# A change to a kernel

A Trainium2 kernel in raw Bass. Each change is traced through the code before it is run; then its result is given, and at the end why.

## The inputs

From the reference program:

~~~python
kernel_name = 'mk_flamingo_gated_d2_seqx_r8_337f64'
~~~

The reference program's inputs, by name, type and shape:

~~~text
x: float32 [16, 64, 512]
ctx_4096: float32 [16, 64, 512]
mask_BxSxS2_ff0: float32 [16, 64, 64]
g_xattn: float32 [2]
g_ffn: float32 [2]
L0_xattn_Wq: float32 [64, 64]
L0_xattn_bq: float32 [64]
L0_xattn_Wk: float32 [64, 64]
L0_xattn_bk: float32 [64]
L0_xattn_Wv: float32 [64, 64]
L0_xattn_bv: float32 [64]
L0_ffn_weight: float32 [512, 512]
L0_ffn_bias: float32 [512]
L0_ffn_centroids: float32 [64, 512]
L0_ffn_assignments: int32 [512]
L1_xattn_wq: float32 [512, 4096]
L1_xattn_wk: float32 [512, 1024]
L1_xattn_wv: float32 [512, 1024]
L1_xattn_wo: float32 [4096, 512]
L1_ffn_w_gate: float32 [256, 512]
L1_ffn_s_wgate: float32 [256]
L1_ffn_w_up: float32 [256, 512]
L1_ffn_s_wup: float32 [256]
L1_ffn_w_down: float32 [512, 256]
L1_ffn_s_wdown: float32 [512]
L1_ffn_inv_gate: float32 [512]
L1_ffn_inv_up: float32 [512]
L1_ffn_inv_inter: float32 [256]
~~~

## The kernel

This version passes the check below. Parts that the changes do not touch are left out, as marked.

~~~python
from contextlib import ExitStack
import numpy as np
import concourse.bass as bass
from concourse import mybir
F32 = mybir.dt.float32
F32R = mybir.dt.float32r
BF16 = mybir.dt.bfloat16
I32 = mybir.dt.int32
ALU = mybir.AluOpType
ACT = mybir.ActivationFunctionType
AX = mybir.AxisListType
P = 128
B, S, D = 16, 64, 512
TOKENS = B * S
TILES = TOKENS // P
# ... lines 16 to 21 stand in the diff
GH = HEADS // KV_HEADS
INNER = 256
# ... lines 24 to 26 left out
def row_sums(nc, dve, c, t, s_sum, s_mv, n):
    nc.vector.bn_stats(c["bn6"][:, t, :], c["x_sb"][:, t, :]).then_inc(s_sum, 1)
    dve.wait_ge(s_sum, n + 1)
    nc.vector.bn_aggr(c["mv"][:, t, :], c["bn6"][:, t, :]).then_inc(s_mv, 1)
def variance_eps(nc, c, s_var):
    nc.vector.tensor_scalar(c["veps"][:, :], c["mv"][:, :, 1], LN_EPS, None, ALU.add).then_inc(s_var, 1)
def inverse_deviation(nc, pool, c, s_var, s_rstd):
    pool.wait_ge(s_var, 1)
    nc.gpsimd.tensor_tensor(c["rstd"][:, :, 0], c["veps"][:, :], c["mhalf"][:, :], ALU.pow)\
      .then_inc(s_rstd, 1)
# ... lines 37 to 42 stand in the diff
        def bank(name):
            return ctx.enter_context(nc.psum_tensor(name, [P, 512], F32))
        def sem(name):
            return ctx.enter_context(nc.semaphore(name))
# ... lines 47 to 52 left out
        xn = sb("xn0", [P, D])
# ... lines 54 to 66 left out
        TP = [bank("TP0"), bank("TP1")]
        OB = bank("OB")
        s_x = [sem(f"x{t}_loaded") for t in range(TILES)]
        s_wq, s_wv, s_par, s_ctx = sem("w_qk_loaded"), sem("w_v_loaded"), sem("params_loaded"), sem("ctx_loaded")
        s_zero = sem("weights_zeroed")
        s_tg = sem("gates_ready")
        s_sum, s_mv, s_var, s_rstd = sem("sums_ready"), sem("mean_var_ready"), sem("var_ready"), sem("rstd_ready")
        s_wqk, s_chi, s_clo = sem("w_qk_split"), sem("ctx_hi_ready"), sem("ctx_lo_ready")
        s_xn = sem("xn_ready")
        s_qk, qk_hi, qk_free = sem("qk_done"), sem("qk_hi_ready"), sem("qk_free")
        s_v, s_vsb = sem("v_done"), sem("v_ready")
        s_r = sem("r_done")
# ... lines 79 to 84 stand in the diff
        VALUE = 6
        block = ctx.enter_context(nc.Block())
        @block.sync
        def _(sp):
            ctx_b = d["ctx"].rearrange("(t b p) n -> t p b n", b=2, p=S)
            def load_ctx(t):
                for h in range(2):
                    sp.dma_start(ctx_two[S * h:S * h + S, :, :], ctx_b[t, :, :, :]).then_inc(s_ctx, 16)
            load_ctx(0)
            for t in range(TILES):
                sp.dma_start(x_sb[:, t, :], d["x"][P * t:P * t + P, :]).then_inc(s_x[t], 16)
# ... lines 96 to 104 left out
        def _(act):
# ... lines 106 to 124 left out
            def tile(t, behind, ahead):
                for u in range(8):
                    act.wait_ge(s_max, 8 * t + u + 1)
                    nc.scalar.activation(prob[:, u % 4, :], RR[u % 3][:, :], ACT.Exp,
                                         bias=nmax[:, u:u + 1], accum_out=zsum[:, u:u + 1])\
# ... lines 130 to 137 left out
                    if u in CTX_SPLIT and ahead:
                        ctx_round(t + 1, CTX_SPLIT.index(u))
                    if u == PROJECT_A and ahead:
# ... lines 141 to 152 stand in the diff
            with act.Fori(1, TILES - 1) as t:
                tile(t, True, True)
# ... lines 155 to 160 stand in the diff
            nc.vector.memset(c["mhalf"][:, :], -0.5).then_inc(s_zero, 1)
            def normalize(t):
                nc.vector.tensor_scalar(xn[:, :], x_sb[:, t, :], mv[:, t, 0:1], rstd[:, t, :],
                                        ALU.subtract, ALU.mult).then_inc(s_xn, 1)
            def qk_rest(t, n):
                dve.wait_ge(qk_hi, 4 * t + n + 1)
                b, is_k = n // 2, n % 2
                if is_k:
                    nc.vector.scalar_tensor_tensor(out=k_lo[:, b, :], in0=QK[1][:, :],
                                                   scalar=b_qk[:, 1:2], in1=k_hi[:, b, :],
                                                   op0=ALU.add, op1=ALU.subtract).then_inc(qk_free, 1)
# ... lines 172 to 175 left out
            def value(t):
                dve.wait_ge(s_v, t + 1)
                nc.vector.tensor_tensor(v_sb[:, :, :], OB[:, :].rearrange("p (j c) -> p j c", j=KC),
                                        bv[:, :, :].rearrange("p b c -> p (b c)").unsqueeze(1)
                                        .broadcast_to([P, KC, P]), ALU.add).then_inc(s_vsb, 1)
# ... lines 181 to 235 left out
            dve.wait_ge(s_mv, TILES)
# ... lines 237 to 242 left out
            with dve.Fori(1, TILES - 1) as t:
                tile(t, True, True)
# ... lines 245 to 255 stand in the diff
                pool.wait_ge(s_chi, 2 * t + b + 1)
                nc.gpsimd.tensor_tensor(ctx_stk[S:P, b, :], ctx_two[S:P, b, :], ctx_stk[S:P, b, :],
                                        ALU.subtract).then_inc(s_clo, 1)
            def tile(t, ahead):
                for u in range(8):
# ... lines 261 to 263 left out
                    nc.gpsimd.tensor_tensor(prob[:, u % 4, :], prob[:, u % 4, :],
                                            rz[:, u:u + 1].broadcast_to([P, D]), ALU.mult).then_inc(s_p, 1)
# ... lines 266 to 271 stand in the diff
            pool.wait_ge(s_zero, 2)
            inverse_deviation(nc, pool, c, s_var, s_rstd)
# ... lines 274 to 279 stand in the diff
                b, w = n // 2, n % 2
                pe.wait_ge(s_clo, 2 * t + b + 1)
                if not first:
# ... lines 283 to 286 left out
            def values(t, first):
                pe.wait_ge(s_xn, t + 1)
                if not first:
                    pe.wait_ge(s_upd, t)
                for j in range(KC):
                    mm = nc.tensor.matmul(OB[:, j * P:(j + 1) * P], xn[:, j * P:(j + 1) * P], w_v[:, :],
# ... lines 293 to 305 left out
            def transposes(t, u, behind):
                pe.wait_ge(s_p, 8 * t + u + 1)
                if u >= 2 or behind:
                    pe.wait_ge(pt_act if u % 2 else pt_dve, 4 * t + u // 2)
                for j in range(KC):
                    mm = nc.tensor.transpose(TP[u % 2][:, j * P:(j + 1) * P],
                                             prob[:, u % 4, j * P:(j + 1) * P], ident[:, :])
                mm.then_inc(s_t, 1)
# ... lines 314 to 351 left out
                transposes(TILES - 1, u, True)
            outputs(TILES - 1)
# ... lines 354 to 361 stand in the diff
        def sb(name, shape, dt=F32):
            return ctx.enter_context(nc.sbuf_tensor(name, shape, dt))
        def bank(name):
# ... lines 365 to 374 stand in the diff
        dense = sb("dense", [P, TILES, D])
        nmax = sb("nmax1", [P, 2])
# ... lines 377 to 380 left out
        hits = sb("hits", [P, 2, CLUSTERS])
        hit_sum = sb("hit_sum", [P, CLUSTERS])
# ... lines 383 to 391 stand in the diff
        TP = [bank("TP0_"), bank("TP1_")]
# ... lines 393 to 402 stand in the diff
                                             sem("rz_ready"), sem("hits_ready"))
# ... lines 404 to 423 stand in the diff
                                     ACT.Copy).then_inc(s_hi, 1)
            def softmax(t, p):
                act.wait_ge(s_maxt, t + 1)
                act.wait_ge(s_dense, 2 * t + 1)
                nc.scalar.activation(e_cl[:, p, :], DA[p][:, 0:CLUSTERS], ACT.Exp,
                                     bias=nmax_t[:, p:p + 1], scale=INV_TEMPERATURE,
# ... lines 430 to 437 left out
                softmax(TILES - 2 + p, p)
        @block.vector
# ... lines 440 to 456 stand in the diff
            def split(t, p):
                dve.wait_ge(s_hi, t + 1)
                nc.vector.tensor_tensor(xt_lo[:, p, :, :], TP[p][:, :].rearrange("p (k t) -> p k t", k=KC),
                                        xt_hi[:, p, :, :], ALU.subtract).then_inc(s_lo, 1)
            def softmax_and_bias(t, p):
# ... lines 462 to 471 left out
            def hit(t, p):
# ... lines 473 to 484 left out
                nc.vector.tensor_tensor(row_gate[:, t, :], row_hit[:, p:p + 1], tg[:, 2:3], ALU.mult)\
                  .then_inc(s_gate, 1)
            for p in range(2):
# ... lines 488 to 500 stand in the diff
            dve.wait_ge(s_cnt, 1)
            nc.vector.tensor_scalar(selected[:, :], CNT[0:CLUSTERS, 0:P], 0.0, None, ALU.is_gt)\
# ... lines 503 to 506 left out
            for t in range(TILES):
                nc.vector.scalar_tensor_tensor(out=dense[:, t, :], in0=dense[:, t, :],
                                               scalar=row_gate[:, t, :], in1=ROW[:, :],
                                               op0=ALU.mult, op1=ALU.mult).then_inc(s_gated, 1)
                if t >= 2:
                    dve.wait_ge(s_upd, t - 1)
                    row_sums(nc, dve, c, t - 2, s_sum_, s_mv, t - 2)
            for t in range(TILES - 2, TILES):
# ... lines 515 to 537 stand in the diff
                pe.wait_ge(s_xn, t + 1)
                for k in range(KC):
                    mm = nc.tensor.transpose(TP[p][:, k * P:(k + 1) * P], xn[:, p, k * P:(k + 1) * P],
                                             ident[:, :])
                mm.then_inc(s_t, 1)
            def products(t, p):
                pe.wait_ge(s_lo, t + 1)
                for k in range(KC):
                    for n, (x, w) in enumerate(((xt_lo, w_hi), (xt_hi, w_lo), (xt_hi, w_hi))):
                        first, last = k == 0 and n == 0, k == KC - 1 and n == 2
                        nc.tensor.matmul(DA[p][:, 0:HALF], x[:, p, k, :], w[:, k, 0:HALF],
                                         start=first, stop=last)
                        mm = nc.tensor.matmul(DB[p][:, 0:HALF], x[:, p, k, :], w[:, k, HALF:W],
                                              start=first, stop=last)
# ... lines 552 to 558 stand in the diff
            with pe.Fori(1, TILES // 2 - 1) as i:
                for p in range(2):
# ... lines 561 to 569 left out
            nc.tensor.matmul(CNT[0:CLUSTERS, 0:P], hit_sum[:, :], ones[:, :], start=True, stop=True)\
              .then_inc(s_cnt, 1)
            pe.wait_ge(s_sel, 1)
# ... lines 573 to 629 stand in the diff
        ("o", 0, 12), ("o", 1, 13), ("o", 2, 14), ("o", 3, 15)]
PIECES = len(OWN) + len(NEXT)
RING = 4
# ... lines 633 to 636 left out
def piece_own(gp, kind, n):
    return PIECES * gp + len(NEXT) + [p[:2] for p in OWN].index((kind, n)) + 1
def piece_first(gp, kind, n):
# ... lines 640 to 648 stand in the diff
        def bank(name):
            return ctx.enter_context(nc.psum_tensor(name, [P, 512], F32))
        def sem(name):
# ... lines 652 to 659 stand in the diff
        wo = [sb(f"wo_{h}", [P, 2, GH, D], F32R) for h in ("hi", "lo")]
        v_stk = sb("v_stk", [P, B, 2 * DH], F32R)
        k_rot = sb("k_rot", [P, TOKENS])
# ... lines 663 to 670 stand in the diff
        nmax = sb("nmax2", [P, 4])
        zsum = sb("zsum2", [P, 4])
        rz = sb("rz2", [P, 4])
        pt_hi = sb("pt_hi", [P, 512], F32R)
        pt_lo = sb("pt_lo", [P, 512], F32R)
        ot_hi = sb("ot_hi", [P, GH, P], F32R)
# ... lines 677 to 684 stand in the diff
        s_masked, s_max, s_exp, s_rz, s_p = (sem("masked_ready"), sem("max_ready"), sem("exp_done"),
                                             sem("rz_ready"), sem("p_ready"))
# ... lines 687 to 718 stand in the diff
                if ahead:
                    for r, (kind, n, _) in enumerate(NEXT):
                        stream(gp + 1, PIECES * gp, PIECES + r, 2 * gp + 2, kind, n)
# ... lines 722 to 724 left out
        def raw_piece(place, kind):
            src = raw[:, place % RING, :]
# ... lines 727 to 737 left out
        def _(pool):
            def split(base, place, parity, kind, n):
                hi, lo = target(parity, kind, n)
                pool.wait_ge(s_hi, base + place + 1)
                nc.gpsimd.tensor_tensor(lo, raw_piece(place, kind), hi, ALU.subtract).then_inc(s_piece, 1)
# ... lines 743 to 770 left out
            with pool.Fori(0, PAIRS - 1) as gp:
                pair(gp, True)
            pair(PAIRS - 1, False)
# ... lines 774 to 780 stand in the diff
                    nc.scalar.activation(e_sb[:, r, :], masked[:, r, :], ACT.Exp, bias=nmax[:, r:r + 1],
                                         accum_out=zsum[:, r:r + 1]).then_inc(s_exp, 1)
            def round_pt(N):
                act.wait_ge(s_t, N + 1)
                nc.scalar.activation(pt_hi[:, :], TB[:, :], ACT.Copy).then_inc(s_pthi, 1)
            def round_ot(N):
                act.wait_ge(s_pv, N + 1)
                nc.scalar.activation(ot_hi[:, :, :].rearrange("p h (b q) -> p b h q", b=2),
                                     PB[:, :].rearrange("p (b h q) -> p b h q", b=2, h=GH),
                                     ACT.Copy).then_inc(s_othi, 1)
            def round_v(gp, tile):
                act.wait_ge(s_v, 8 * gp + tile + 1)
                for b in range(2):
                    rows = slice(S * b, S * b + S)
                    nc.scalar.activation(v_stk[rows, 2 * tile + b, :], VB[rows, 0:2 * DH], ACT.Copy)\
                      .then_inc(s_vhi, 1)
            def round_piece(base, place, parity, kind, n):
                slot = place % RING
# ... lines 799 to 808 stand in the diff
                    if n >= 1:
# ... lines 810 to 827 left out
            with act.Fori(0, PAIRS - 1) as gp:
                pair(gp, True)
# ... lines 830 to 836 stand in the diff
                v = src[:, :].rearrange("p (b s) -> p b s", s=S)
                a = rope_a[:, :].rearrange("p (b s) -> p b s", s=S)
                b = rope_b[:, :].rearrange("p (b s) -> p b s", s=S)
                if not first:
                    dve.wait_ge(s_rot, job)
                nc.vector.tensor_tensor(a, v, cos.broadcast_to([P, 8, S]), ALU.mult).then_inc(s_parts, 1)
                for h in range(2):
                    rows, other = slice(S * h, S * h + S), slice(S * (1 - h), S * (1 - h) + S)
                    nc.vector.tensor_tensor(b[other], v[rows], sin[rows].broadcast_to([S, 8, S]), ALU.mult)\
                      .then_inc(s_parts, 1)
            def rope_q(job, M, h, first=False):
                dve.wait_ge(s_q, M + 1)
                rope_parts(job, QB[h % 2], 0, first)
            def rope_k(job, K):
                dve.wait_ge(s_k, K + 1)
                rope_parts(job, KB, 1)
            def rest_v(gp, tile):
                dve.wait_ge(s_vhi, 2 * (8 * gp + tile) + 2)
                for b in range(2):
                    rows, other = slice(S * b, S * b + S), slice(S * (1 - b), S * (1 - b) + S)
                    nc.vector.tensor_tensor(v_stk[other, 2 * tile + b, :], VB[rows, 0:2 * DH],
                                            v_stk[rows, 2 * tile + b, :], ALU.subtract).then_inc(s_vlo, 1)
# ... lines 859 to 867 left out
            def normalize(N, n):
                dve.wait_ge(s_exp, 4 * N + 4)
                nc.vector.reciprocal(rz[:, :], zsum[:, :]).then_inc(s_rz, 1)
                dve.wait_ge(s_rz, N + 1)
                if n:
                    dve.wait_ge(s_t, N)
                nc.vector.tensor_tensor(p_dup[:, :, :, :], e_sb[:, :, :].unsqueeze(2).broadcast_to([P, 4, 2, S]),
                                        rz[:, :].unsqueeze(2).unsqueeze(3).broadcast_to([P, 4, 2, S]),
                                        ALU.mult).then_inc(s_p, 1)
            def rest_pt(N):
                dve.wait_ge(s_pthi, N + 1)
                nc.vector.tensor_tensor(pt_lo[:, :], TB[:, :], pt_hi[:, :], ALU.subtract).then_inc(s_ptlo, 1)
            def rest_ot(N):
                dve.wait_ge(s_othi, N + 1)
                nc.vector.tensor_tensor(ot_lo[:, :, :].rearrange("p h (b q) -> p b h q", b=2),
                                        PB[:, :].rearrange("p (b h q) -> p b h q", b=2, h=GH),
                                        ot_hi[:, :, :].rearrange("p h (b q) -> p b h q", b=2),
                                        ALU.subtract).then_inc(s_otlo, 1)
            def accumulate(N, tile):
                dve.wait_ge(s_o, N + 1)
# ... lines 888 to 899 stand in the diff
            def pair(gp, ahead):
                for n in range(SLOTS):
                    N = SLOTS * gp + n
# ... lines 903 to 920 left out
                N = SLOTS * gp + SLOTS
# ... lines 922 to 935 left out
        def _(pe):
# ... lines 937 to 940 left out
            def query(out, half, h):
                cols = slice(512 * half, 512 * half + 512)
                for k in range(KC):
                    mm = three(out, [w[:, h, k, :] for w in wq], [x[:, k, cols] for x in (xt_hi, xt_lo)],
                               k == 0, k == KC - 1)
                mm.then_inc(s_q, 1)
            def key(half):
                cols = slice(512 * half, 512 * half + 512)
                for k in range(KC):
                    mm = three(KB[:, :], [w[:, k, :] for w in wk], [x[:, k, cols] for x in (ctx_hi, ctx_lo)],
                               k == 0, k == KC - 1)
                mm.then_inc(s_k, 1)
            def value(tile):
                cols = slice(P * tile, P * tile + P)
                for k in range(KC):
# ... lines 956 to 974 stand in the diff
                    pe.wait_ge(s_ptlo, N)
                for r in range(4):
                    mm = nc.tensor.transpose(TB[:, r * P:(r + 1) * P],
                                             p_dup[:, r, :, :].rearrange("p a k -> p (a k)"), ident[:, :])
                mm.then_inc(s_t, 1)
            def outputs(gp, N, n):
# ... lines 981 to 988 left out
                for h in range(GH):
                    mm = three(OB[:, :], [o[:, h, :] for o in (ot_hi, ot_lo)], [w[:, g, h, :] for w in wo],
# ... lines 991 to 1019 left out
            def pair(gp, ahead):
                for n in range(SLOTS):
                    N = SLOTS * gp + n
# ... lines 1023 to 1037 left out
                    if n in K_SLOTS and (n != 13 or ahead):
                        K = K_SLOTS.index(n) + 1
# ... lines 1040 to 1053 left out
                N = SLOTS * gp + SLOTS
# ... lines 1055 to 1061 left out
def quantised_swiglu(nc, d, c, out):
    x_sb, ident, tg = c["x_sb"], c["ident"], c["tg"]
    mv, rstd = c["mv"], c["rstd"]
    IC = INNER // P
    SMOOTH, QUANTISE, GATE_UP, INTER, DOWN = STAGES = range(5)
    with ExitStack() as ctx:
        def sb(name, shape, dt=F32):
            return ctx.enter_context(nc.sbuf_tensor(name, shape, dt))
        def bank(name):
            return ctx.enter_context(nc.psum_tensor(name, [P, 512], F32))
        def sem(name):
            return ctx.enter_context(nc.semaphore(name))
# ... lines 1074 to 1101 left out
        TQ = [bank("TG"), bank("TU")]
        GU = [bank("GU0"), bank("GU1")]
        TI, DN = bank("TI"), bank("DN")
        s_wgu, s_wd, s_small = sem("wgu_loaded"), sem("wd_loaded"), sem("small_loaded")
        s_whi, s_wlo = sem("w_hi_ready"), sem("w_lo_ready")
# ... lines 1107 to 1109 left out
        s_qm, s_clip, s_t, s_qt, s_mm = (sem("quantised"), sem("clipped"), sem("t_done"), sem("q_t_ready"),
                                         sem("gate_up_done"))
# ... lines 1112 to 1118 left out
        block = ctx.enter_context(nc.Block())
# ... lines 1120 to 1129 left out
        def _(sp):
            sp.dma_start(inv_gu[:, 1, :], d["inv_up"].partition_broadcast(P)).then_inc(s_inv, 16)
            for n, name in enumerate(("w_gateT", "w_upT")):
                sp.dma_start(wgu_raw[:, n, :, :], d[name].rearrange("(k p) n -> p k n", p=P)).then_inc(s_wgu, 16)
            sp.dma_start(wd_raw[:, :, :], d["w_downT"].rearrange("(k p) n -> p k n", p=P)).then_inc(s_wd, 16)
            out_t = out.rearrange("(t p) n -> t p n", p=P)
            with sp.Fori(0, TILES) as t:
                sp.wait_ge(s_x, t + 1)
                sp.dma_start(out_t[t, :, :], x_sb[:, t, :]).then_inc(s_out, 16)
            sp.wait_ge(s_out, 16 * TILES)
# ... lines 1140 to 1211 left out
            def normalize(t):
                nc.vector.tensor_scalar(xb[:, :], x_sb[:, t, :], mv[:, t, 0:1], rstd[:, t, :],
                                        ALU.subtract, ALU.mult).then_inc(s_xb, 1)
# ... lines 1215 to 1286 left out
        def _(pe):
            def transposes(t, p, first):
                pe.wait_ge(s_clip, t + 1)
                if not first:
                    pe.wait_ge(s_qt, 2 * t)
                for n in range(2):
                    for k in range(KC):
                        mm = nc.tensor.transpose(TQ[n][:, k * P:(k + 1) * P], qm[:, p, n, k * P:(k + 1) * P],
                                                 ident[:, :])
                mm.then_inc(s_t, 1)
# ... lines 1297 to 1311 left out
            def down(t):
                pe.wait_ge(s_wlo, 2)
                pe.wait_ge(s_qit, t + 1)
                for k in range(IC):
                    for h in (1, 0):
                        mm = nc.tensor.matmul(DN[:, :], qi_t[:, k, :], wd[h][:, k, :],
# ... lines 1318 to 1329 left out
def rope_tables(scale):
    inv = (1.0 / 10000.0 ** (np.arange(0, DH, 2, dtype=np.float32) / np.float32(DH))).astype(np.float32)
    ang = (np.arange(S, dtype=np.float32)[:, None] * inv[None, :]).astype(np.float32).T
# ... lines 1333 to 1338 stand in the diff
            return ctx.enter_context(nc.sbuf_tensor(name, shape, dt))
        c = {
            "x_sb": sb("x_sb", [P, TILES, D]),
            "ident": sb("ident", [P, P]),
            "tg": sb("tg", [P, 4]),
            "mv": sb("mv", [P, TILES, 2]),
            "veps": sb("veps", [P, TILES]),
            "rstd": sb("rstd", [P, TILES, 1]),
            "bn6": sb("bn6", [P, TILES, 6]),
            "mhalf": sb("mhalf", [P, TILES]),
# ... lines 1349 to 1358 stand in the diff
            quantised_swiglu(nc, d, c, out)
        else:
            with nc.semaphore("st") as st, nc.Block() as block:
                @block.sync
                def _(sp):
                    sp.dma_start(out.rearrange("(t p) n -> p t n", p=P), c["x_sb"][:, :, :]).then_inc(st, 16)
                    sp.wait_ge(st, 16)
# ... lines 1366 to 1406 left out
~~~

## The check

Each version is built for the chip and then run in the instruction-level simulator with its race detector on. The run must end, and the outputs must be finite and agree with the reference within bounds. A version can fail by a data race, a semaphore race, a deadlock, NaN or inf, wrong values, a read of memory that it has not written, or a refusal by the build. The simulator fills memory that was never written with NaN and refuses most reads of bytes that still belong to an earlier tile. The race detector takes semaphore waits and drains, with what follows from them, as order. Queue order serves between TensorE's matmuls and transposes, except in the row-tile case below; on another engine it does not order a compute instruction's write after an earlier compute instruction's read, whatever the distance. It also counts as data races, when nothing orders them, two engines on one PSUM bank and 32-partition quadrant, reads included; two matmuls from different row tiles of one tiling mode into one bank and quadrant; and two Pool instructions in which different Q7 cores both read or both write the same 16 partitions, the cores being counted from each operand's start partition. A wait on an engine's compute instruction covers its earlier compute instructions. Most reads of SBUF or PSUM bytes last written under another tensor's name are refused, padding included.

## Change 1, to the kernel above

~~~diff
--- before.py
+++ after.py
@@ -16,6 +16,7 @@
 KC = D // P
 LN_EPS = 1e-5
 CLUSTERS = 64
+W = CLUSTERS + D
 THRESHOLD = 0.01
 INV_TEMPERATURE = 10.0
 HEADS, KV_HEADS, DH = 32, 8, 128
@@ -37,6 +38,10 @@
 def channel_attention(nc, d, c):
     x_sb, ident, tg = c["x_sb"], c["ident"], c["tg"]
     mv, rstd = c["mv"], c["rstd"]
+    eighths = [c[n][:, :, :].rearrange("p k (h n) -> p (k h) n", h=TILES // KC)
+               for n in ("ctx_raw", "ctx_hi", "ctx_lo")]
+    ctx_raw, ctx_hi, ctx_lo = eighths
+    w_raw, w_hi, w_lo = c["w_raw"], c["w_hi"], c["w_lo"]
     with ExitStack() as ctx:
         def sb(name, shape, dt=F32):
             return ctx.enter_context(nc.sbuf_tensor(name, shape, dt))
@@ -79,6 +84,9 @@
         s_max, s_exp, s_rz, s_p = sem("max_ready"), sem("exp_done"), sem("rz_ready"), sem("prob_ready")
         s_t, pt_act, pt_dve = sem("t_done"), sem("pt_by_act"), sem("pt_by_dve")
         s_o, s_upd = sem("o_done"), sem("x_updated")
+        s_raw, s_thi, s_tlo = sem("ctxT_loaded"), sem("ctxT_hi_ready"), sem("ctxT_lo_ready")
+        s_w, s_whi, s_wlo = sem("w_loaded"), sem("w_hi_ready"), sem("w_lo_ready")
+        s_var2, s_rstd2 = sem("new_var_ready"), sem("new_rstd_ready")
         PROJECT_A, PROJECT_B = 4, 2
         CTX_SPLIT = (1, 5)
         UPDATE = 4
@@ -141,12 +149,19 @@
                         qk_round(t + 1, 0)
                     if u == PROJECT_A + 1 and ahead:
                         qk_round(t + 1, 1)
+                act.wait_ge(s_raw, 16)
+                nc.scalar.activation(ctx_hi[:, t, :], ctx_raw[:, t, :], ACT.Copy).then_inc(s_thi, 1)
             ctx_round(0, 0)
             act.wait_ge(s_wq, 32)
             nc.scalar.activation(w_qk_hi[:, :, :], w_qk[:, :, :], ACT.Copy).then_inc(s_wqk, 1)
             ctx_round(0, 1)
             qk_round(0, 0)
             qk_round(0, 1)
+            act.dma_start(c["ctx_raw"][:, :, :], d["ctxT"].rearrange("(k p) n -> p k n", p=P)).then_inc(s_raw, 16)
+            act.dma_start(w_raw[:, :, :], d["w_cl"].rearrange("(k p) n -> p k n", p=P)).then_inc(s_w, 16)
+            act.dma_start(c["bias0"][:, :], d["bias0"].partition_broadcast(P)).then_inc(c["s_small"], 16)
+            act.dma_start(c["assign_i"][:, :], d["assign"].partition_broadcast(CLUSTERS)).then_inc(c["s_small"], 16)
+            act.dma_start(c["cluster_id"][:, :], d["cluster_ids"]).then_inc(c["s_small"], 16)
             act.wait_ge(s_tg, 16)
             nc.scalar.activation(tg[:, :], tg[:, :], ACT.Tanh).then_inc(s_tg, 1)
             tile(0, False, True)
@@ -155,6 +170,8 @@
             tile(TILES - 1, True, False)
             for u in (5, 7):
                 evacuate(TILES - 1, u)
+            act.wait_ge(s_w, 16)
+            nc.scalar.activation(w_hi[:, :, :], w_raw[:, :, :], ACT.Copy).then_inc(s_whi, 1)
         @block.vector
         def _(dve):
             nc.vector.memset(w_v[:, :], 0.0).then_inc(s_zero, 1)
@@ -245,11 +262,16 @@
             tile(TILES - 1, True, False)
             inverse(TILES - 1, 7)
             evacuate(TILES - 1, 6)
+            dve.wait_ge(s_whi, 1)
+            nc.vector.tensor_tensor(w_lo[:, :, :], w_raw[:, :, :], w_hi[:, :, :], ALU.subtract)\
+              .then_inc(s_wlo, 1)
             update(TILES - 1)
             new_rows(TILES - 1)
             dve.wait_ge(s_sum, 2 * TILES)
             for t in range(TILES):
                 nc.vector.bn_aggr(mv[:, t, :], c["bn6"][:, t, :]).then_inc(s_mv, 1)
+            dve.wait_ge(s_mv, 2 * TILES)
+            variance_eps(nc, c, s_var2)
         @block.gpsimd
         def _(pool):
             def ctx_rest(t, b):
@@ -266,6 +288,9 @@
                     if u in CTX_SPLIT and ahead:
                         pool.wait_ge(s_p, 8 * t + u + 1)
                         ctx_rest(t + 1, CTX_SPLIT.index(u))
+                pool.wait_ge(s_thi, t + 1)
+                nc.gpsimd.tensor_tensor(ctx_lo[:, t, :], ctx_raw[:, t, :], ctx_hi[:, t, :],
+                                        ALU.subtract).then_inc(s_tlo, 1)
             ctx_rest(0, 0)
             ctx_rest(0, 1)
             pool.wait_ge(s_clo, 2)
@@ -274,6 +299,7 @@
             with pool.Fori(0, TILES - 1) as t:
                 tile(t, True)
             tile(TILES - 1, False)
+            inverse_deviation(nc, pool, c, s_var2, s_rstd2)
         @block.tensor
         def _(pe):
             def project(t, n, first=False):
@@ -354,8 +380,8 @@
 def clustered_linear(nc, d, c):
     x_sb, ident, tg = c["x_sb"], c["ident"], c["tg"]
     mv, rstd = c["mv"], c["rstd"]
-    ctx_hi, ctx_lo, ctx_raw = c["ctx_hi"], c["ctx_lo"], c["ctx_raw"]
-    W = CLUSTERS + D
+    w_hi, w_lo, bias, assign_i, cluster_id, s_small = (c[n] for n in ("w_hi", "w_lo", "bias0", "assign_i",
+                                                                      "cluster_id", "s_small"))
     HALF = W // 2
     DENSE_A = HALF - CLUSTERS
     with ExitStack() as ctx:
@@ -365,10 +391,6 @@
             return ctx.enter_context(nc.psum_tensor(name, [P, 512], F32))
         def sem(name):
             return ctx.enter_context(nc.semaphore(name))
-        w_raw = sb("w_raw", [P, KC, W])
-        w_hi = sb("w_hi", [P, KC, W], F32R)
-        w_lo = sb("w_lo", [P, KC, W], F32R)
-        bias = sb("bias0", [P, D])
         xn = sb("xn1", [P, 2, D])
         xt_hi = sb("xt_hi", [P, 2, KC, P], F32R)
         xt_lo = sb("xt_lo", [P, 2, KC, P], F32R)
@@ -383,9 +405,7 @@
         ones = sb("ones", [P, P])
         row_hit = sb("row_hit", [P, 2])
         row_gate = sb("row_gate", [P, TILES, 1])
-        assign_i = sb("assign_i", [CLUSTERS, D], I32)
         assign_f = sb("assign_f", [CLUSTERS, D])
-        cluster_id = sb("cluster_id", [CLUSTERS, 1])
         one_hot = sb("one_hot", [CLUSTERS, D])
         selected = sb("selected", [CLUSTERS, P])
         gated = sb("gated", [P, 2, D])
@@ -393,10 +413,6 @@
         DA = [bank("DA0"), bank("DA1")]
         DB = [bank("DB0"), bank("DB1")]
         CNT, ROW = bank("CNT"), bank("ROW")
-        s_w, s_small, s_raw = sem("w_loaded"), sem("small_loaded"), sem("ctxT_loaded")
-        s_whi, s_wlo = sem("w_hi_ready"), sem("w_lo_ready")
-        s_ctx = sem("ctx_split")
-        s_var, s_rstd = sem("var_ready"), sem("rstd_ready")
         s_xn, s_t, s_hi, s_lo = sem("xn_ready"), sem("t_done"), sem("xt_hi_ready"), sem("xt_lo_ready")
         s_mm, s_dense = sem("dense_done"), sem("dense_ready")
         s_max, s_maxt, s_exp, s_rz, s_hit = (sem("max_ready"), sem("max_scaled"), sem("exp_done"),
@@ -404,20 +420,15 @@
         s_row, s_gate, s_sum = sem("row_hit_ready"), sem("row_gate_ready"), sem("hit_sum_steps")
         s_const, s_af, s_oh = sem("consts_ready"), sem("assign_f_ready"), sem("one_hot_ready")
         s_cnt, s_sel, s_rowsel = sem("count_done"), sem("selected_ready"), sem("rowsel_done")
-        s_gated, s_upd, s_var2 = sem("gated_ready"), sem("x_updated"), sem("new_var_ready")
+        s_gated, s_upd = sem("gated_ready"), sem("x_updated")
         s_sum_, s_mv = sem("sums_ready"), sem("mean_var_ready")
+        s_var, s_rstd = sem("var_ready"), sem("rstd_ready")
         block = ctx.enter_context(nc.Block())
         @block.sync
         def _(sp):
-            sp.dma_start(w_raw[:, :, :], d["w_cl"].rearrange("(k p) n -> p k n", p=P)).then_inc(s_w, 16)
-            sp.dma_start(bias[:, :], d["bias0"].partition_broadcast(P)).then_inc(s_small, 16)
-            sp.dma_start(assign_i[:, :], d["assign"].partition_broadcast(CLUSTERS)).then_inc(s_small, 16)
-            sp.dma_start(cluster_id[:, :], d["cluster_ids"]).then_inc(s_small, 16)
-            sp.dma_start(ctx_raw[:, :, :], d["ctxT"].rearrange("(k p) n -> p k n", p=P)).then_inc(s_raw, 16)
+            load_ahead(sp, d, c)
         @block.scalar
         def _(act):
-            act.wait_ge(s_w, 16)
-            nc.scalar.activation(w_hi[:, :, :], w_raw[:, :, :], ACT.Copy).then_inc(s_whi, 1)
             def split(t, p):
                 act.wait_ge(s_t, t + 1)
                 nc.scalar.activation(xt_hi[:, p, :, :], TP[p][:, :].rearrange("p (k t) -> p k t", k=KC),
@@ -440,17 +451,6 @@
         def _(dve):
             nc.vector.memset(ones[:, :], 1.0).then_inc(s_const, 1)
             nc.vector.memset(hit_sum[:, :], 0.0).then_inc(s_const, 1)
-            variance_eps(nc, c, s_var)
-            dve.wait_ge(s_whi, 1)
-            nc.vector.tensor_tensor(w_lo[:, :, :], w_raw[:, :, :], w_hi[:, :, :], ALU.subtract)\
-              .then_inc(s_wlo, 1)
-            dve.wait_ge(s_small, 48)
-            nc.vector.tensor_copy(assign_f[:, :], assign_i[:, :]).then_inc(s_af, 1)
-            dve.wait_ge(s_af, 1)
-            nc.vector.tensor_scalar(one_hot[:, :], assign_f[:, :], cluster_id[:, 0:1], None,
-                                    ALU.is_equal).then_inc(s_oh, 1)
-            dve.wait_ge(s_rstd, 1)
-            dve.wait_ge(s_const, 2)
             def normalize(t, p):
                 nc.vector.tensor_scalar(xn[:, p, :], x_sb[:, t, :], mv[:, t, 0:1], rstd[:, t, :],
                                         ALU.subtract, ALU.mult).then_inc(s_xn, 1)
@@ -488,13 +488,25 @@
                 normalize(p, p)
             for p in range(2):
                 split(p, p)
-            with dve.Fori(0, TILES // 2 - 1) as i:
+            dve.wait_ge(s_small, 48)
+            nc.vector.tensor_copy(assign_f[:, :], assign_i[:, :]).then_inc(s_af, 1)
+            dve.wait_ge(s_af, 1)
+            nc.vector.tensor_scalar(one_hot[:, :], assign_f[:, :], cluster_id[:, 0:1], None,
+                                    ALU.is_equal).then_inc(s_oh, 1)
+            dve.wait_ge(s_const, 2)
+            for p in range(2):
+                normalize(p + 2, p)
+            def tile(t, p, ahead):
+                softmax_and_bias(t, p)
+                split(t + 2, p)
+                if ahead:
+                    normalize(t + 4, p)
+                hit(t, p)
+            with dve.Fori(0, TILES // 2 - 2) as i:
                 for p in range(2):
-                    normalize(2 * i + p + 2, p)
-                for p in range(2):
-                    softmax_and_bias(2 * i + p, p)
-                    split(2 * i + p + 2, p)
-                    hit(2 * i + p, p)
+                    tile(2 * i + p, p, True)
+            for p in range(2):
+                tile(TILES - 4 + p, p, False)
             for p in range(2):
                 softmax_and_bias(TILES - 2 + p, p)
                 hit(TILES - 2 + p, p)
@@ -515,23 +527,14 @@
                 dve.wait_ge(s_upd, t + 1)
                 row_sums(nc, dve, c, t, s_sum_, s_mv, t)
             dve.wait_ge(s_mv, TILES)
-            variance_eps(nc, c, s_var2)
+            variance_eps(nc, c, s_var)
         @block.gpsimd
         def _(pool):
-            inverse_deviation(nc, pool, c, s_var, s_rstd)
-            pool.wait_ge(s_raw, 16)
-            for k in range(KC):
-                nc.gpsimd.tensor_copy(ctx_hi[:, k, :], ctx_raw[:, k, :]).then_inc(s_ctx, 1)
-                pool.wait_ge(s_ctx, 2 * k + 1)
-                nc.gpsimd.tensor_tensor(ctx_lo[:, k, :], ctx_raw[:, k, :], ctx_hi[:, k, :], ALU.subtract)\
-                  .then_inc(s_ctx, 1)
             for t in range(TILES):
                 pool.wait_ge(s_gated, t + 1)
                 nc.gpsimd.tensor_tensor(x_sb[:, t, :], x_sb[:, t, :], dense[:, t, :], ALU.add)\
                   .then_inc(s_upd, 1)
-            pool.wait_ge(s_var2, 1)
-            nc.gpsimd.tensor_tensor(rstd[:, :, 0], c["veps"][:, :], c["mhalf"][:, :], ALU.pow)\
-              .then_inc(s_rstd, 1)
+            inverse_deviation(nc, pool, c, s_var, s_rstd)
         @block.tensor
         def _(pe):
             def transposes(t, p):
@@ -552,7 +555,6 @@
                 mm.then_inc(s_mm, 1)
             transposes(0, 0)
             transposes(1, 1)
-            pe.wait_ge(s_wlo, 1)
             for p in range(2):
                 products(p, p)
                 transposes(p + 2, p)
@@ -573,57 +575,6 @@
             pe.wait_ge(s_oh, 1)
             nc.tensor.matmul(ROW[:, :], selected[:, :], one_hot[:, :], start=True, stop=True)\
               .then_inc(s_rowsel, 1)
-def transpose_normalized(nc, c, xt_hi, xt_lo):
-    x_sb, ident = c["x_sb"], c["ident"]
-    mv, rstd = c["mv"], c["rstd"]
-    with ExitStack() as ctx:
-        xn = ctx.enter_context(nc.sbuf_tensor("xn2", [P, 2, D], F32))
-        TP = [ctx.enter_context(nc.psum_tensor(f"TPx{p}", [P, 512], F32)) for p in range(2)]
-        def sem(name):
-            return ctx.enter_context(nc.semaphore(name))
-        s_xn, s_t, s_hi, s_lo = sem("xn_ready"), sem("t_done"), sem("xt_hi_ready"), sem("xt_lo_ready")
-        block = ctx.enter_context(nc.Block())
-        def columns(t):
-            return bass.ts(t, P)
-        @block.vector
-        def _(dve):
-            def normalize(t, p):
-                nc.vector.tensor_scalar(xn[:, p, :], x_sb[:, t, :], mv[:, t, 0:1], rstd[:, t, :],
-                                        ALU.subtract, ALU.mult).then_inc(s_xn, 1)
-            for p in range(2):
-                normalize(p, p)
-            def rest(t, p):
-                dve.wait_ge(s_hi, t + 1)
-                nc.vector.tensor_tensor(xt_lo[:, :, columns(t)], TP[p][:, :].rearrange("p (k t) -> p k t", k=KC),
-                                        xt_hi[:, :, columns(t)], ALU.subtract).then_inc(s_lo, 1)
-            with dve.Fori(0, TILES // 2 - 1) as i:
-                for p in range(2):
-                    rest(2 * i + p, p)
-                    normalize(2 * i + p + 2, p)
-            for p in range(2):
-                rest(TILES - 2 + p, p)
-        @block.scalar
-        def _(act):
-            with act.Fori(0, TILES // 2) as i:
-                for p in range(2):
-                    act.wait_ge(s_t, 2 * i + p + 1)
-                    nc.scalar.activation(xt_hi[:, :, columns(2 * i + p)],
-                                         TP[p][:, :].rearrange("p (k t) -> p k t", k=KC),
-                                         ACT.Copy).then_inc(s_hi, 1)
-        @block.tensor
-        def _(pe):
-            def transposes(t, p):
-                pe.wait_ge(s_xn, t + 1)
-                for k in range(KC):
-                    mm = nc.tensor.transpose(TP[p][:, k * P:(k + 1) * P], xn[:, p, k * P:(k + 1) * P],
-                                             ident[:, :])
-                mm.then_inc(s_t, 1)
-            for p in range(2):
-                transposes(p, p)
-            with pe.Fori(1, TILES // 2) as i:
-                for p in range(2):
-                    pe.wait_ge(s_lo, 2 * i + p - 1)
-                    transposes(2 * i + p, p)
 OWN = [("q", 0, 0), ("q", 1, 1), ("q", 2, 2), ("k", 0, 2), ("q", 3, 3),
        ("o", 0, 4), ("o", 1, 5), ("o", 2, 6), ("o", 3, 6)]
 NEXT = [("v", 0, 7), ("v", 1, 7), ("q", 0, 8), ("q", 1, 9), ("q", 2, 10), ("k", 0, 10), ("q", 3, 11),
@@ -640,9 +591,33 @@
     return PIECES * gp + [p[:2] for p in NEXT].index((kind, n)) + 1
 def q_job(gp, n):
     return JOBS * gp + 5 + n + sum(s < n for s in K_SLOTS) - (n <= K_SLOTS[-1] - SLOTS)
+def weight_views(d):
+    return {"q": d["wq"].rearrange("(k p) (g h n) -> g h p k n", p=P, h=GH, n=DH),
+            "k": d["wk"].rearrange("(k p) (g n) -> g p k n", p=P, n=DH),
+            "v": d["wv"].rearrange("(k p) (g n) -> g p k n", p=P, n=2 * DH),
+            "o": d["wo"].rearrange("(g h p) n -> g h p n", p=P, h=GH)}
+def load_piece(sp, c, views, gp, g, slot, kind, n):
+    if kind == "o":
+        dst, src = c["raw"][:, slot, :], views["o"][g, n]
+    elif kind == "v":
+        dst = c["raw"][:, slot, :].rearrange("p (k n) -> p k n", n=2 * DH)
+        src = views["v"][gp, :, 2 * n:2 * n + 2, :]
+    else:
+        dst = c["raw"][:, slot, :].rearrange("p (k n) -> p k n", n=DH)
+        src = views["q"][g, n] if kind == "q" else views["k"][g]
+    sp.dma_start(dst, src).then_inc(c["s_raw"][slot], 16)
+def load_ahead(sp, d, c):
+    views = weight_views(d)
+    for place, (kind, n, _) in enumerate(NEXT[:RING]):
+        load_piece(sp, c, views, 0, 0, place, kind, n)
+    for h in range(2):
+        sp.dma_start(c["mask"][S * h:S * h + S, :, :], d["mask"]).then_inc(c["s_tab"], 16)
+    sp.dma_start(c["rope"][:, :, :], d["rope"]).then_inc(c["s_tab"], 16)
 def grouped_attention(nc, d, c):
     x_sb, ident, tg = c["x_sb"], c["ident"], c["tg"]
+    mv, rstd = c["mv"], c["rstd"]
     ctx_hi, ctx_lo = c["ctx_hi"], c["ctx_lo"]
+    raw, mask, rope, s_raw, s_tab = (c[n] for n in ("raw", "mask", "rope", "s_raw", "s_tab"))
     with ExitStack() as ctx:
         def sb(name, shape, dt=F32):
             return ctx.enter_context(nc.sbuf_tensor(name, shape, dt))
@@ -652,8 +627,6 @@
             return ctx.enter_context(nc.semaphore(name))
         xt_hi = sb("xT_hi", [P, KC, TOKENS], F32R)
         xt_lo = sb("xT_lo", [P, KC, TOKENS], F32R)
-        transpose_normalized(nc, c, xt_hi, xt_lo)
-        raw = sb("raw", [P, RING, 512])
         wq = [sb(f"wq_{h}", [P, GH, KC, P], F32R) for h in ("hi", "lo")]
         wk = [sb(f"wk_{h}", [P, KC, P], F32R) for h in ("hi", "lo")]
         wv = [sb(f"wv_{h}", [P, KC, 2 * DH], F32R) for h in ("hi", "lo")]
@@ -663,8 +636,6 @@
         q_rot = sb("q_rot", [P, 2, 8, GH, S])
         rope_a = sb("rope_a", [P, 512])
         rope_b = sb("rope_b", [P, 512])
-        rope = sb("rope", [P, 4, S])
-        mask = sb("mask", [P, B, S])
         masked = sb("masked", [P, 4, S])
         e_sb = sb("e_sb", [P, 4, S])
         p_dup = sb("p_dup", [P, 4, 2, S])
@@ -677,8 +648,8 @@
         ot_lo = sb("ot_lo", [P, GH, P], F32R)
         QB = [bank("QB0"), bank("QB1")]
         KB, VB, SB_, TB, PB, OB = (bank(n) for n in ("KB", "VB2", "SB", "TB", "PB", "OB2"))
-        s_tab, s_raw, s_piece = sem("tables_loaded"), [sem(f"raw{r}_loaded") for r in range(RING)], sem("pieces_split")
-        s_hi = sem("piece_hi_ready")
+        s_hi, s_piece = sem("piece_hi_ready"), sem("pieces_split")
+        s_xn, s_xt, s_xhi, s_xlo = sem("xn_ready"), sem("xn_transposed"), sem("xt_hi_ready"), sem("xt_lo_ready")
         s_q, s_k, s_v = sem("q_done"), sem("k_done"), sem("v_done")
         s_s, s_t, s_pv, s_o = sem("scores_done"), sem("t_done"), sem("pv_done"), sem("o_done")
         s_parts, s_rot = sem("rope_parts_ready"), sem("rotated")
@@ -687,32 +658,22 @@
         s_pthi, s_ptlo, s_othi, s_otlo = sem("pt_hi_ready"), sem("pt_lo_ready"), sem("ot_hi_ready"), sem("ot_lo_ready")
         s_vhi, s_vlo, s_acc = sem("v_hi_ready"), sem("v_lo_ready"), sem("x_accumulated")
         s_sum, s_mv, s_var, s_rstd = sem("sums_ready"), sem("mean_var_ready"), sem("var_ready"), sem("rstd_ready")
-        wq_d = d["wq"].rearrange("(k p) (g h n) -> g h p k n", p=P, h=GH, n=DH)
-        wk_d = d["wk"].rearrange("(k p) (g n) -> g p k n", p=P, n=DH)
-        wv_d = d["wv"].rearrange("(k p) (g n) -> g p k n", p=P, n=2 * DH)
-        wo_d = d["wo"].rearrange("(g h p) n -> g h p n", p=P, h=GH)
+        xn = q_rot[:, 1, :, :, :].rearrange("p (t b) h s -> p t (b h s)", t=4)
+        TX = [SB_, TB]
+        views = weight_views(d)
         block = ctx.enter_context(nc.Block())
-        def source(gp, g, kind, n):
-            return {"q": lambda: wq_d[g, n], "k": lambda: wk_d[g], "o": lambda: wo_d[g, n],
-                    "v": lambda: wv_d[gp, :, 2 * n:2 * n + 2, :]}[kind]()
         def target(parity, kind, n):
             return {"q": lambda: [w[:, n, :, :] for w in wq], "k": lambda: [w[:, :, :] for w in wk],
                     "o": lambda: [w[:, parity, n, :] for w in wo],
                     "v": lambda: [w[:, 2 * n:2 * n + 2, :] for w in wv]}[kind]()
         @block.sync
         def _(sp):
-            for h in range(2):
-                sp.dma_start(mask[S * h:S * h + S, :, :], d["mask"]).then_inc(s_tab, 16)
             def stream(gp, base, place, g, kind, n):
-                slot = place % RING
+                sp.wait_ge(s_piece, base + place - RING + 1)
+                load_piece(sp, c, views, gp, g, place % RING, kind, n)
+            for place, (kind, n, _) in enumerate(NEXT):
                 if place >= RING:
-                    sp.wait_ge(s_piece, base + place - RING + 1)
-                w = source(gp, g, kind, n)
-                wide = 2 * DH if kind == "v" else DH
-                dst = raw[:, slot, :] if kind == "o" else raw[:, slot, :].rearrange("p (k n) -> p k n", n=wide)
-                sp.dma_start(dst, w).then_inc(s_raw[slot], 16)
-            for place, (kind, n, _) in enumerate(NEXT):
-                stream(0, 0, place, 0, kind, n)
+                    stream(0, 0, place, 0, kind, n)
             def pair(gp, ahead):
                 for r, (kind, n, _) in enumerate(OWN):
                     stream(gp, PIECES * gp, len(NEXT) + r, 2 * gp + 1, kind, n)
@@ -774,7 +735,6 @@
             inverse_deviation(nc, pool, c, s_var, s_rstd)
         @block.scalar
         def _(act):
-            act.dma_start(rope[:, :, :], d["rope"]).then_inc(s_tab, 16)
             def exps(N):
                 act.wait_ge(s_max, N + 1)
                 for r in range(4):
@@ -799,10 +759,21 @@
                 act.wait_ge(s_raw[slot], (16 // RING) * (base + place - slot) + 16)
                 nc.scalar.activation(target(parity, kind, n)[0], raw_piece(place, kind), ACT.Copy)\
                   .then_inc(s_hi, 1)
-            for place, (kind, n, _) in enumerate(NEXT):
-                round_piece(0, place, 0, kind, n)
-                if 2 <= place < 6:
-                    round_v(0, place - 2)
+            def round_x(t):
+                act.wait_ge(s_xt, t + 1)
+                nc.scalar.activation(xt_hi[:, :, P * t:P * t + P],
+                                     TX[t % 2][:, :].rearrange("p (k t) -> p k t", k=KC),
+                                     ACT.Copy).then_inc(s_xhi, 1)
+            def first_pieces(a, b):
+                for place in range(a, b):
+                    round_piece(0, place, 0, *NEXT[place][:2])
+            first_pieces(0, 2)
+            for t in range(TILES):
+                round_x(t)
+                if t % 2:
+                    round_v(0, t // 2)
+                first_pieces(2 + (t + 1) // 2, 2 + (t + 2) // 2)
+            first_pieces(6, len(NEXT))
             def pair(gp, ahead):
                 for n in range(SLOTS):
                     N = SLOTS * gp + n
@@ -830,7 +801,6 @@
             pair(PAIRS - 1, False)
         @block.vector
         def _(dve):
-            dve.wait_ge(s_tab, 48)
             def rope_parts(job, src, is_k, first=False):
                 cos = rope[:, 2 * is_k, :].unsqueeze(1)
                 sin = rope[:, 2 * is_k + 1, :].unsqueeze(1)
@@ -888,12 +858,29 @@
                 nc.vector.scalar_tensor_tensor(out=x_sb[:, tile, :], in0=OB[:, :], scalar=tg[:, 1:2],
                                                in1=x_sb[:, tile, :], op0=ALU.mult, op1=ALU.add)\
                   .then_inc(s_acc, 1)
-            for tile in range(4):
-                rest_v(0, tile)
-            for h in range(GH):
-                rope_q(q_job(0, h - GH), h, h, first=(h == 0))
-                if h == 1:
-                    rope_k(q_job(0, h - GH) + 1, 0)
+            def normalize_x(t):
+                nc.vector.tensor_scalar(xn[:, t % 4, :], x_sb[:, t, :], mv[:, t, 0:1], rstd[:, t, :],
+                                        ALU.subtract, ALU.mult).then_inc(s_xn, 1)
+            def rest_x(t):
+                dve.wait_ge(s_xhi, t + 1)
+                nc.vector.tensor_tensor(xt_lo[:, :, P * t:P * t + P],
+                                        TX[t % 2][:, :].rearrange("p (k t) -> p k t", k=KC),
+                                        xt_hi[:, :, P * t:P * t + P], ALU.subtract).then_inc(s_xlo, 1)
+            for t in range(4):
+                normalize_x(t)
+            for t in range(TILES):
+                rest_x(t)
+                if t < 4:
+                    normalize_x(t + 4)
+                if t % 2:
+                    rest_v(0, t // 2)
+                if t == 3:
+                    dve.wait_ge(s_tab, 48)
+                if t >= 4:
+                    h = t - 4
+                    rope_q(q_job(0, h - GH), h, h, first=(h == 0))
+                    if h == 1:
+                        rope_k(q_job(0, h - GH) + 1, 0)
             def final_rows(tile):
                 dve.wait_ge(s_acc, SLOTS * PAIRS - TILES + tile + 1)
                 row_sums(nc, dve, c, tile, s_sum, s_mv, tile)
@@ -956,19 +943,34 @@
                     mm = three(VB[:, 0:2 * DH], [x[:, k, cols] for x in (ctx_hi, ctx_lo)],
                                [w[:, k, :] for w in wv], k == 0, k == KC - 1)
                 mm.then_inc(s_v, 1)
-            pe.wait_ge(s_piece, piece_first(0, "v", 1))
-            for tile in range(4):
-                if tile:
-                    pe.wait_ge(s_vlo, 2 * tile)
-                value(tile)
-            for h in range(GH):
-                pe.wait_ge(s_piece, piece_first(0, "q", h))
-                if h >= 2:
-                    pe.wait_ge(s_parts, 3 * q_job(0, h - 2 - GH) + 3)
-                query(QB[h % 2][:, :], 0, h)
-                if h == 1:
-                    pe.wait_ge(s_piece, piece_first(0, "k", 0))
-                    key(0)
+            def transpose_x(t):
+                pe.wait_ge(s_xn, t + 1)
+                if t >= 2:
+                    pe.wait_ge(s_xlo, t - 1)
+                for k in range(KC):
+                    mm = nc.tensor.transpose(TX[t % 2][:, k * P:(k + 1) * P], xn[:, t % 4, k * P:(k + 1) * P],
+                                             ident[:, :])
+                mm.then_inc(s_xt, 1)
+            for t in range(TILES):
+                transpose_x(t)
+                if t == 1:
+                    pe.wait_ge(s_piece, piece_first(0, "v", 1))
+                if t % 2:
+                    if t > 1:
+                        pe.wait_ge(s_vlo, 2 * (t // 2))
+                    value(t // 2)
+                if t >= 4:
+                    h = t - 4
+                    if h == 0:
+                        pe.wait_ge(s_xlo, 4)
+                    pe.wait_ge(s_piece, piece_first(0, "q", h))
+                    if h >= 2:
+                        pe.wait_ge(s_parts, 3 * q_job(0, h - 2 - GH) + 3)
+                    query(QB[h % 2][:, :], 0, h)
+                    if h == 1:
+                        pe.wait_ge(s_piece, piece_first(0, "k", 0))
+                        key(0)
+            pe.wait_ge(s_xlo, TILES)
             def transposes(N, n):
                 pe.wait_ge(s_p, N + 1)
                 if n:
@@ -1333,6 +1335,23 @@
     cos, sin = np.cos(ang), np.sin(ang)
     return (np.concatenate([cos, cos]) * scale).astype(np.float32), \
            (np.concatenate([sin, -sin]) * scale).astype(np.float32)
+def layer_0(nc, d, c, upto):
+    with ExitStack() as ctx:
+        def sb(name, shape, dt=F32):
+            return ctx.enter_context(nc.sbuf_tensor(name, shape, dt))
+        both = c | {
+            "ctx_raw": sb("ctx_raw", [P, KC, TOKENS]),
+            "w_raw": sb("w_raw", [P, KC, W]),
+            "w_hi": sb("w_hi", [P, KC, W], F32R),
+            "w_lo": sb("w_lo", [P, KC, W], F32R),
+            "bias0": sb("bias0", [P, D]),
+            "assign_i": sb("assign_i", [CLUSTERS, D], I32),
+            "cluster_id": sb("cluster_id", [CLUSTERS, 1]),
+            "s_small": ctx.enter_context(nc.semaphore("linear_small_loaded")),
+        }
+        channel_attention(nc, d, both)
+        if upto >= 2:
+            clustered_linear(nc, d, both)
 def program(nc, d, out, upto=4):
     with ExitStack() as ctx:
         def sb(name, shape, dt=F32):
@@ -1349,10 +1368,14 @@
             "ctx_hi": sb("ctx_hi", [P, KC, TOKENS], F32R),
             "ctx_lo": sb("ctx_lo", [P, KC, TOKENS], F32R),
         }
-        channel_attention(nc, d, c)
-        if upto >= 2:
-            with nc.sbuf_tensor("ctx_raw", [P, KC, TOKENS], F32) as ctx_raw:
-                clustered_linear(nc, d, c | {"ctx_raw": ctx_raw})
+        c |= {
+            "raw": sb("raw", [P, RING, 512]),
+            "mask": sb("mask", [P, B, S]),
+            "rope": sb("rope", [P, 4, S]),
+            "s_raw": [ctx.enter_context(nc.semaphore(f"raw{r}_loaded")) for r in range(RING)],
+            "s_tab": ctx.enter_context(nc.semaphore("tables_loaded")),
+        }
+        layer_0(nc, d, c, upto)
         if upto >= 3:
             grouped_attention(nc, d, c)
         if upto >= 4:
~~~

### Trace

1. Hunks in order.
- `W` becomes a module constant.
- `channel_attention` gains eighth views of `ctx_raw/ctx_hi/ctx_lo`, the `w_*` buffers and new semaphores `s_raw, s_thi, s_tlo, s_w, s_whi, s_wlo, s_var2, s_rstd2`.
- ACT there issues five DMAs, rounds one eighth of ctxT per tile and rounds `w_hi` at the end. DVE makes `w_lo` and `veps`. Pool makes `ctx_lo` eighths and `rstd`.
- `clustered_linear` loses those loads and splits. Its SP runs `load_ahead`, and its DVE loop is reordered.
- `transpose_normalized` is removed.
- `weight_views`, `load_piece` and `load_ahead` are new.
- `grouped_attention` takes `raw, mask, rope, s_raw, s_tab` from `c`. Its `xn` is a view of `q_rot[:, 1]`, and `TX = [SB_, TB]`. The transposes of x interleave with value, query and key on ACT, DVE and PE.
- `layer_0` holds the shared layer-0 buffers, and `program` allocates the five moved entries.

2. Eighths. `TILES` is 1024/128 = 8 and `KC` is 4, so h = 2. `[P,4,1024]` becomes `[P,8,512]`; the steps merge, and index t runs 0..7. ACT waits `s_raw` 16 before its first read, then writes `ctx_hi[:, t, :]`. Pool waits `s_thi >= t+1` and writes `ctx_lo[:, t, :]`. Each eighth is written once, so nothing is overwritten. Pool reads `ctx_raw` behind ACT's wait on the DMA, which orders it.

3. `w_hi`/`w_lo` and the statistics. ACT waits `s_w` 16, writes `w_hi` and raises `s_whi`; DVE waits 1 and writes `w_lo` from SBUF operands. Does DVE wait on an ACT instruction that itself depends on later DVE work? ACT's rounding comes after `evacuate(TILES - 1, 7)`, and DVE's wait comes after `inverse(TILES - 1, 7)` and its own evacuation. The update follows the wait, and no printed ACT line needs it. On the printed lines no cycle is seen; the bodies of `evacuate` and `update` are left out. `variance_eps` waits `s_mv` 16, that is, all second aggregations. Pool writes `rstd` only after `s_var2`, which covers DVE's earlier normalizations reading `rstd`.

4. Clustered DVE loop. Normalize 0,1; split 0,1; then normalize 2,3 into `xn[:, p]`. Does a normalize overwrite rows PE still reads? `split(p,p)` waits `s_hi`, ACT waited `s_t`, so transpose p is complete. Trip i=0: softmax 0, split 2, normalize 4, hit 0; then 1, 3, 5. Trip i=1: t=2 gives split 4, normalize 6; t=3 gives split 5, normalize 7. The tail t=4,5 splits 6,7, and the last pair only finishes. Indices stay below 8. The removed `pe.wait_ge(s_wlo, 1)` and `s_rstd` wait go with work that now finishes in the previous block. `s_small` 48 matches the three small DMAs.

5. `load_ahead`. It loads NEXT places 0..3 (v0, v1, q0, q1) into slots 0..3, plus two mask halves and rope: `s_tab` reaches 48, which DVE still awaits at t == 3, before the first `rope_q`. The main stream then starts at place 4 with `s_piece >= 1`. Each slot semaphore still counts 16 per piece. The names are allocated once in `program`, so the written and read names agree.

6. Space. In `grouped_attention` the five entries only move from inner to outer scope, so that total does not grow there. Layer 0 gains about 60 KiB while holding little of the attention weights; its full list is left out, so no total is formed.

7. `xn` and `TX`. `q_rot[:, 1]` holds 8·4·64 = 2048 floats, or 4 slots of 512. `normalize_x(t+4)` follows `rest_x(t)`, which waits `s_xhi >= t+1`, which follows `s_xt >= t+1`: transpose t has read the slot. `transpose_x(t)` for t >= 2 waits `s_xlo >= t-1`, so both readers of bank `TX[t % 2]` are done. `pe.wait_ge(s_xlo, TILES)` protects SB and TB from later use.

8. Do the interleaved pieces arrive before PE needs them? NEXT places: 0 v0, 1 v1, 2 q0, 3 q1, 4 q2, 5 k0, 6 q3. `piece_first` returns index + 1, so q0 needs `s_piece` 3, q1 needs 4, and k0 needs 6. Pool's `split` raises `s_piece` by one per piece after `s_hi >= base + place + 1`, and ACT's `round_piece` raises `s_hi`.

9. ACT's loop `first_pieces(2 + (t + 1) // 2, 2 + (t + 2) // 2)` by hand, after `first_pieces(0, 2)`:
- t=0: range(2,3), place 2. t=1: range(3,3), none.
- t=2: range(3,4), place 3. t=3: range(4,4), none.
- t=4: range(4,5), place 4. t=5: range(5,5), none.
- t=6: range(5,6), place 5, but after `round_x(6)`. t=7: none; place 6 onward follows the loop.

10. PE by hand.
- t=1: `s_piece` 2, value(0). t=3: value(1).
- t=4: transpose_x(4), `s_xlo` 4, `s_piece` 3 met by place 2, query 0.
- t=5: transpose_x(5), value(2), `s_piece` 4 met by place 3, query 1. Then h == 1: `pe.wait_ge(s_piece, piece_first(0, "k", 0))` asks for 6.

At that point PE has issued transposes 0..5, so `s_xt` is 6. ACT completes `round_x(5)`, then `round_v(0, 2)` on `s_v >= 3`, which value(2) supplied. No piece follows at t=5. At t=6 `round_x(6)` does `act.wait_ge(s_xt, 7)`.

11. Can anything break the tie? `s_xt` is raised only at the end of `transpose_x`, and transpose_x(6) stands behind PE's wait for 6. `s_hi` has reached 5 (places 0..4), so Pool's split of place 5 waits for 6 and `s_piece` stops at 5. SP cannot help: k0 may well be loaded into slot 1, but ACT is the engine that rounds it. DVE gets no further than t=5, whose `rope_k` waits `s_k >= 1` from the key that never runs. PE waits on Pool, Pool on ACT, ACT on PE: a closed cycle at fixed counts, independent of timing. For this tie Pool's left-out lines can only order its splits; they cannot produce `s_hi` 6.

12. Weighing. The layer-0 changes close on the printed lines, and the `q_rot` alias and bank reuse are ordered. The cycle at t=5 in the grouped prologue is certain on every schedule: place 5 is rounded one tile later than key(0) needs it. The forecast is that the run stops there without finishing.

Verdict before the run: it deadlocks (chance of passing: 3 in 100).

### Result

The version deadlocked.

~~~text
DeadlockException: Deadlock detected!
simulate(): machine quiescent with 53 timeline(s) still parked — deadlock:
  core 0 I-1645: parked on SemWait { wait: SyncWait { sync_type: semaphore, id: 178, ant_name: Some("pieces_split"), wait_mode: sem_ge_imm, wait_value: Some(6), wait_reg: None }, receive_overhead_ns: 0 }
  core 0 I-1856: parked on SemWait { wait: SyncWait { sync_type: semaphore, id: 177, ant_name: Some("piece_hi_ready"), wait_mode: sem_ge_imm, wait_value: Some(6), wait_reg: None }, receive_overhead_ns: 35 }
  core 0 I-2184: parked on SemWait { wait: SyncWait { sync_type: semaphore, id: 180, ant_name: Some("xn_transposed"), wait_mode: sem_ge_imm, wait_value: Some(7), wait_reg: None }, receive_overhead_ns: 8 }
[cut]
~~~

## Trying a fix

Steps 9 to 11 found it: ACT's `xn_transposed` 7 is `round_x(6)`, Pool's `piece_hi_ready` 6 is place 5. `pieces_split` 6 fits PE's key wait or SP's place 9; the list is cut. Place 5 must precede `round_x(6)`; advancing ACT's pieces keeps the interleaving.

~~~diff
--- before.py
+++ after.py
@@ -768,11 +768,11 @@
                 for place in range(a, b):
                     round_piece(0, place, 0, *NEXT[place][:2])
-            first_pieces(0, 2)
+            first_pieces(0, 3)
             for t in range(TILES):
                 round_x(t)
                 if t % 2:
                     round_v(0, t // 2)
-                first_pieces(2 + (t + 1) // 2, 2 + (t + 2) // 2)
-            first_pieces(6, len(NEXT))
+                first_pieces(3 + (t + 1) // 2, 3 + (t + 2) // 2)
+            first_pieces(7, len(NEXT))
             def pair(gp, ahead):
                 for n in range(SLOTS):
~~~

ACT now rounds places 0 to 2 first, then 3, 4, 5 and 6 at t = 0, 2, 4 and 6, so place 5 no longer stands behind transpose 6. Its load needs only `s_piece` 2, and place 6 needs 3. Each place is still rounded once and in order, and no space is added. The remaining risk is the left-out order of Pool's splits and rotations, or a later race that the deadlock hid; neither looks likely. Chance of passing: 87 in 100.

The patched version passed the check.

The run confirms the patched order of pieces ends, free of the deadlock and of any reported race; it was not run on a chip. The patch cures the fault: place 5 now follows `round_x(4)` instead of `round_x(6)`, with no wait added. It gives up no part of the change: places 3 to 6 are rounded between ACT's `round_x` calls, and only place 2 moves in front of them. The left-out order of Pool's splits and rotations proved compatible.

## Why change 1 failed

The deciding rule comes from the code: a wait can never pass when its semaphore cannot reach the count without an instruction that stands, directly or through other engines, behind that same wait. The earlier kernel was protected because x was transposed in a separate block, so ACT had passed all its waits on these transposes before it rounded a piece.

A chip would hang too; the Trainium skill's page "Debugging Trainium Hangs" lists unsatisfiable semaphore waits as a cause. Not run there.

The trace in hindsight. The forecast was right. Step 9 decided it, by running the ACT range for every t; step 10 set PE's demand beside it, and step 11 closed the cycle.

One claim rests on left-out lines: step 11's that Pool's hidden lines "can only order its splits". It does not carry the cycle. Step 3's doubt about `evacuate` and `update`, and step 6's unformed space total, are settled by the patched version's pass.

To carry over. When a separate phase is merged into a loop shared by several engines, tabulate per trip what each engine has signalled and what the others demand, checking that no item is produced behind a wait that its consumer can satisfy only after it has passed its own wait for that item. Integer-division schedules need every trip evaluated.
